# A change to a kernel

A Trainium2 kernel in raw Bass. Each change is traced through the code before it is run; then its result is given, and at the end why.

## The inputs

The reference program's inputs, by name, type and shape:

~~~text
x: float32 [4, 512, 128]
ctx_512: float32 [4, 77, 64]
g_xattn: float32 [4]
g_ffn: float32 [4]
L0_xattn_Wq: float32 [128, 128]
L0_xattn_bq: float32 [128]
L0_xattn_Wk: float32 [64, 128]
L0_xattn_bk: float32 [128]
L0_xattn_Wv: float32 [64, 128]
L0_xattn_bv: float32 [128]
L0_xattn_Wo: float32 [128, 128]
L0_xattn_bo: float32 [128]
L0_ffn_w1: float32 [512, 128]
L0_ffn_b1: float32 [512]
L0_ffn_w2: float32 [128, 512]
L0_ffn_b2: float32 [128]
L0_ffn_gamma: float32 [128]
L0_ffn_beta: float32 [128]
L1_xattn_ln1_g: float32 [128]
L1_xattn_ln1_b: float32 [128]
L1_xattn_ln2_g: float32 [128]
L1_xattn_ln2_b: float32 [128]
L1_xattn_a1_wq: float32 [16, 128, 32]
L1_xattn_a1_wk: float32 [16, 128, 32]
L1_xattn_a1_wv: float32 [16, 128, 32]
L1_xattn_a1_li1_w: float32 [512, 128]
L1_xattn_a1_li1_b: float32 [128]
L1_xattn_a1_lnx_g: float32 [128]
L1_xattn_a1_lnx_b: float32 [128]
L1_xattn_a1_lny_g: float32 [128]
L1_xattn_a1_lny_b: float32 [128]
L1_xattn_a1_ln3_g: float32 [128]
L1_xattn_a1_ln3_b: float32 [128]
L1_xattn_a1_li2_w: float32 [128, 512]
L1_xattn_a1_li2_b: float32 [512]
L1_xattn_a1_li3_w: float32 [512, 128]
L1_xattn_a1_li3_b: float32 [128]
L1_xattn_a2_wq: float32 [16, 128, 32]
L1_xattn_a2_wk: float32 [16, 64, 32]
L1_xattn_a2_wv: float32 [16, 64, 32]
L1_xattn_a2_li1_w: float32 [512, 128]
L1_xattn_a2_li1_b: float32 [128]
L1_xattn_a2_lnx_g: float32 [128]
L1_xattn_a2_lnx_b: float32 [128]
L1_xattn_a2_lny_g: float32 [64]
L1_xattn_a2_lny_b: float32 [64]
L1_xattn_a2_ln3_g: float32 [128]
L1_xattn_a2_ln3_b: float32 [128]
L1_xattn_a2_li2_w: float32 [128, 512]
L1_xattn_a2_li2_b: float32 [512]
L1_xattn_a2_li3_w: float32 [512, 128]
L1_xattn_a2_li3_b: float32 [128]
L1_ffn_Wq: float32 [16, 8, 128]
L1_ffn_bq: float32 [16, 8]
L1_ffn_Wk: float32 [16, 8, 128]
L1_ffn_bk: float32 [16, 8]
L1_ffn_Wv: float32 [16, 8, 128]
L1_ffn_bv: float32 [16, 8]
L1_ffn_We: float32 [8, 128, 128]
L1_ffn_be: float32 [8, 128]
L1_ffn_Wsw: float32 [8, 128]
L1_ffn_bsw: float32 [8]
L1_ffn_gamma: float32 [128]
L1_ffn_beta: float32 [128]
L2_xattn_Wq: float32 [128, 128]
L2_xattn_bq: float32 [128]
L2_xattn_Wk: float32 [64, 128]
L2_xattn_bk: float32 [128]
L2_xattn_Wv: float32 [64, 128]
L2_xattn_bv: float32 [128]
L2_ffn_rW1: float32 [128, 256]
L2_ffn_rb1: float32 [256]
L2_ffn_rW2: float32 [256, 4]
L2_ffn_rb2: float32 [4]
L2_ffn_We1: float32 [4, 128, 512]
L2_ffn_be1: float32 [4, 512]
L2_ffn_We2: float32 [4, 512, 128]
L2_ffn_be2: float32 [4, 128]
L3_xattn_Wq: float32 [128, 128]
L3_xattn_Wkv: float32 [256, 64]
L3_xattn_Wo: float32 [128, 128]
L3_ffn_Wqkv: float32 [384, 128]
L3_ffn_bqkv: float32 [384]
L3_ffn_Wo: float32 [128, 128]
L3_ffn_bo: float32 [128]
L3_ffn_g1: float32 [128]
L3_ffn_be1: float32 [128]
L3_ffn_g2: float32 [128]
L3_ffn_be2: float32 [128]
L3_ffn_Wg: float32 [8, 128]
L3_ffn_W1: float32 [8, 128, 512]
L3_ffn_b1: float32 [8, 512]
L3_ffn_W2: float32 [8, 512, 128]
L3_ffn_b2: float32 [8, 128]
~~~

## The kernel

This version passes the check below. Parts that the changes do not touch are left out, as marked.

~~~python
from contextlib import ExitStack
import concourse.bass as bass
import numpy as np
from concourse import mybir
F32 = mybir.dt.float32
BF16 = mybir.dt.bfloat16
ALU = mybir.AluOpType
ACT = mybir.ActivationFunctionType
AX = mybir.AxisListType
B, S, D = 4, 512, 128
C, KC = 64, 77
HEADS = 16
HID = 512
NT = S // 128
SLOTS = 2
# ... lines 16 to 84 left out
    def did(self, *name):
        self.n += 1
        if name:
            self.table[name] = self.n
        return self.sem, 1
# ... lines 90 to 94 left out
def program(nc, xT, ctxT, const, packs, l2w, w1, w2, out, tables):
    ctx = ExitStack()
    with ctx:
# ... lines 98 to 101 left out
        ps = ctx.enter_context(nc.psum_tensor("ps", [128, 8, 512], F32))
        PSB = [ps[:, b, :] for b in range(8)]
        def lin(u):
            return PSB[u]
        def scb(i):
            return PSB[2 + i]
        def aux(u):
            return PSB[6 + u]
        ncst = sum(n for _, n in CONST)
        cst = sb("cst", [128, ncst])
        K, at = {}, 0
# ... lines 113 to 132 left out
        xs = sb("xs", [128, SLOTS, S])
        xn = sb("xn", [128, SLOTS, S])
        sq = sb("sq", [128, SLOTS, S])
        rs = sb("rs", [128, SLOTS, S])
        x1 = sb("x1", [128, SLOTS, S])
        x2 = sb("x2", [128, SLOTS, S])
# ... lines 139 to 180 left out
        TENSOR = Steps(sem("tensor_steps"), tables[0])
        SCALAR = Steps(sem("scalar_steps"), tables[1])
        VECTOR = Steps(sem("vector_steps"), tables[2])
# ... lines 184 to 186 left out
        U = range(SLOTS)
# ... lines 188 to 309 left out
        def tokens(i):
            return flat[:, 2048 + ROW * i:2048 + ROW * i + ROW] if i < 15 else xs[:, 0, 0:ROW]
# ... lines 312 to 327 left out
        def hidden(k):
            return (x1 if k % 4 < 2 else x2)[:, k % 2, :]
        def answer(k):
            return (part, sq, rs)[k // 8][:, k // 4 % 2, 128 * (k % 4):128 * (k % 4) + 128]
# ... lines 332 to 346 left out
        scores, shares, shares_t = xs[:, 0, :], xs[:, 1, :], spare[:, 0:512]
# ... lines 348 to 357 left out
        def zs(n):
            return (x1 if n < 2 else x2)[:, n % 2, :]
        def squares(n):
            return (sq if n < 2 else part)[:, n % 2, :]
# ... lines 362 to 368 left out
        def _(sp):
# ... lines 370 to 373 left out
            for g in ("l3", "l1", "l1f", "l2"):
# ... lines 375 to 412 left out
        def _(pool):
# ... lines 414 to 450 left out
            with pool.Fori(0, TURNS) as t:
                pool.wait_ge(loaded["l0"], 16)
                pool.tensor_tensor(value_bias[:], K["ident"], W["l0"]["bv"].to_broadcast([128, 128]), ALU.mult)\
                    .then_inc(*POOL.did("l0x", "bias"))
                ones_beside("l0x", None)
# ... lines 456 to 458 left out
                ones_beside("l3x", "l2x y")
# ... lines 460 to 479 left out
                                        None).then_inc(scattered, 16)
            for k in range(TILES):
                pool.wait_ge(*VECTOR["moe answer", k])
                pool.indirect_dma_start(answers, bass.IndirectOffsetOnAxis(ap=token_of(k), axis=0), answer(k), None)\
                    .then_inc(answered, 16)
# ... lines 485 to 500 stand in the diff
                    if h and h[0] == "R":
                        pe.wait_ge(*VECTOR[tag, "max", h[1], h[2]])
                    elif h and h[0] == "turned":
                        pe.wait_ge(*SCALAR[tag, "shift", h[1]])
                    elif h:
                        pe.wait_ge(*SCALAR[tag, "exp", h[1], h[2]])
                def rowscores(u, a):
# ... lines 508 to 510 left out
                    if a == 0:
                        pe.wait_ge(*VECTOR[tag, "kv", u])
# ... lines 513 to 579 left out
                def shares(u):
                    x = 34 + u
                    free_late(x)
                    for hf in (0, 1):
                        pe.wait_ge(*SCALAR[tag, "kept", u, hf])
                        mm = pe.matmul(PSB[cbank(x)], K["swapped"][:, 128 * hf:128 * hf + 128], (xn if hf == 0 else sq)[:, u, :],
# ... lines 586 to 589 left out
                for a in range(8):
                    if a and dh == 8:
                        unread(PSB[0], 1)
                    rowscores(0, a)
                unread(PSB[0], 3)
                turned(0)
                unread(PSB[0], 2)
# ... lines 597 to 611 left out
                if dh == 8:
                    pe.wait_ge(*SCALAR[tag, "kept", 0, 0])
                    unread(PSB[0], 2)
# ... lines 615 to 638 left out
            def attend(project, joined):
# ... lines 640 to 645 left out
                def rowscore(p, c):
# ... lines 647 to 650 left out
                    if i == 0 and c == 0 and p <= 8:
                        pe.wait_ge(*SCALAR["a1 made", min(4 * k + 3, 23) if k < 2 else 23])
                    at = slice(32 * c, 32 * c + 32)
                    pe.matmul(rbank(x), qT[at, u, k, 128 * i:128 * i + 128], keyT(u, k)[at, :], start=True, stop=True,
                              tile_position=(32 * c, 0)).then_inc(*TENSOR.did("a1", "R", p, c))
# ... lines 656 to 663 left out
                def colscore(n, g):
# ... lines 665 to 675 left out
                    else:
                        pe.wait_ge(*SCALAR["a1 made", 23])
# ... lines 678 to 689 left out
                              stop=True, tile_position=(32 * c, 0)).then_inc(*TENSOR.did("a1", "T", n, g))
# ... lines 691 to 705 left out
                    for c in range(4):
                        at = 128 * k + 32 * c
                        mm = pe.matmul(PSB[0][32 * c:32 * c + 32, 0:hi], vals(u, j)[:, at:at + 32], prob(n)[:, c, 0:hi],
                                       start=j == 3, stop=j == 0, tile_position=(0, 32 * c), skip_group_check=True)
                    mm.then_inc(*TENSOR.did("a1", "AV", n))
                for p in range(5):
# ... lines 712 to 717 stand in the diff
                for m in range(34):
                    if m % 4 == 3 and m < 28:
                        turned((m + 1) // 4)
                    for g in range(4):
                        if g == 2 and 1 <= m < 27:
# ... lines 723 to 736 left out
            def attend_past(token_values, logits):
# ... lines 738 to 778 left out
                              stop=True, tile_position=(32 * c, 0)).then_inc(*TENSOR.did("l1f", "T", n, g))
                def suffix(u):
                    pe.wait_ge(*VECTOR["l1f v", u])
                    for j in (3, 2, 1, 0):
                        mm = pe.matmul(PSB[5 - 5 * u][:, 0:128 * (j + 1)], x2[:, u, 128 * j:128 * j + 128],
# ... lines 784 to 832 left out
                for m in range(34):
# ... lines 834 to 852 left out
                    if 26 <= m < 32:
                        unread(PSB[2 if m < 28 else 3], 2)
                return shares
            def linear(tag, w, src, ready, rows=None):
                for u in U:
                    for r in ready(u):
                        pe.wait_ge(*r)
                    pe.matmul(lin(u), w, src(u), start=True, stop=True).then_inc(*TENSOR.did(tag, u))
            def chunks4(tag, w, src, ready, last_reader):
                for u in U:
                    for r in ready(u):
                        pe.wait_ge(*r)
                    for c in range(4):
                        if u:
                            pe.wait_ge(*last_reader(c))
                        pe.matmul(scb(c), w[:, 128 * c:128 * c + 128], src(u), start=True, stop=True)\
                            .then_inc(*TENSOR.did(tag, u, c))
            def reduce4(tag, w, src, ready):
                for u in U:
                    for r in ready(u):
                        pe.wait_ge(*r)
                    for c in range(4):
                        mm = pe.matmul(lin(u), w[:, 128 * c:128 * c + 128], src(u)[:, c, :], start=c == 0, stop=c == 3)
                    mm.then_inc(*TENSOR.did(tag, u))
            def context_kv(tag, wk, wv, src, dh):
                for u in U:
                    for g in range(4 if dh == 32 else 1):
                        pe.matmul(scb(2 * u)[:, KC * g:KC * g + KC], wk[:, 128 * g:128 * g + 128], src[:, u, :],
                                  start=True, stop=True)
                    nv = 512 if dh == 32 else 128
                    mm = pe.matmul(scb(2 * u + 1)[0:KC, 0:nv], src[:, u, :], wv[:, 0:nv], start=True, stop=tag != "l0x")
                    if tag == "l0x":
                        if u == 0:
                            pe.wait_ge(*POOL["l0x", "bias"])
                        mm = pe.matmul(scb(2 * u + 1)[0:KC, 0:nv], K["ones"][:, 0:KC], value_bias[:], start=False, stop=True)
                    mm.then_inc(*TENSOR.did(tag, "kv", u))
            def mlp(tag, w2, w3):
                chunks4(tag + " h", w2, lambda u: xn[:, u, :], lambda u: [VECTOR[tag + " in", u]],
                        lambda c: SCALAR[tag + " gelu", 0, c])
                reduce4(tag + " y", w3, lambda u: hid[u], lambda u: [SCALAR[tag + " gelu", u, 3]])
            def cw_turn(tag, e):
                for u in U:
                    pe.wait_ge(*VECTOR[tag + " cw", u])
                    for i in range(4):
                        mm = pe.transpose(aux(u)[0:e, 128 * i:128 * i + 128], sm(u, 64 + 16 * i, e), ident)
                    mm.then_inc(*TENSOR.did(tag + " cwT", u))
            def experts(tag, E, W1, W2, src):
                def up(n):
                    e, u = n // 2, n % 2
                    for c in range(4):
                        if n:
                            pe.wait_ge(*SCALAR[tag + " act", (n - 1) // 2, (n - 1) % 2, c])
                        mm = pe.matmul(scb(c), W1(e)[:, 128 * c:128 * c + 128], src(u), start=True, stop=True)
# ... lines 906 to 908 left out
                    pe.matmul(aux(u), ident[0:E, e:e + 1].to_broadcast([E, 128]), cwT(u, E),
                              start=True, stop=True).then_inc(*TENSOR.did(tag + " rep", e, u))
                def down(n):
# ... lines 912 to 915 left out
                    for c in range(4):
                        mm = pe.matmul(lin(u), W2(e)[:, 128 * c:128 * c + 128], hid[u][:, c, :], start=c == 0,
# ... lines 918 to 927 left out
            for a in (0, 1):
                pe.wait_ge(*VECTOR["wabs", a])
                pe.matmul(lin(0)[:, a:a + 1], K["ones"], wabs[:, a:a + 1], start=True, stop=True)\
                    .then_inc(*TENSOR.did("wsum", a))
            pe.wait_ge(loaded["ctx"], 16)
            NC = B * KC
            pe.matmul(lin(1)[0:64, 0:NC], K["centre64"][0:64, :], call[:], start=True, stop=True)\
                .then_inc(*TENSOR.did("ctx c"))
            pe.wait_ge(*SCALAR["ctx sq"])
            pe.matmul(aux(1)[0:64, 0:NC], K["mean64"][0:64, :], sq[0:64, 0, 0:NC], start=True, stop=True)\
                .then_inc(*TENSOR.did("ctx v"))
# ... lines 939 to 947 stand in the diff
                for u in U:
                    pe.wait_ge(*VECTOR["l0x res", u])
# ... lines 950 to 956 stand in the diff
                        mm = pe.transpose(auxb[:, 128 * i:128 * i + 128], tq(u)[:, 128 * i:128 * i + 128], identb[:])
                    mm.then_inc(*TENSOR.did("l0f q1T", u))
                for u in U:
                    pe.wait_ge(*(VECTOR if u else SCALAR)["l0f xq", u])
                    for i in range(4):
                        if u:
                            pe.wait_ge(*VECTOR["l0f h", 0, i])
                        pe.matmul(scb(i), xq(u)[:, 128 * i:128 * i + 128], w1q[:], start=True, stop=True)\
                            .then_inc(*TENSOR.did("l0f h", u, i))
                def turned2(u, i):
                    sbb = scb(i).bitcast(BF16)
                    for c in range(4):
                        mm = pe.transpose(sbb[:, 128 * c:128 * c + 128],
                                          tq2(u)[:, 512 * i + 128 * c:512 * i + 128 * c + 128], identb[:])
                    mm.then_inc(*TENSOR.did("l0f q2T", u, i))
                def second(u, i):
                    for c in range(4):
# ... lines 974 to 979 stand in the diff
                pe.wait_ge(*VECTOR["l0f q2", 1])
                for i in range(4):
                    pe.wait_ge(*SCALAR["l0f xq2", 0, i])
                    turned2(1, i)
                    second(0, i)
                for i in range(4):
                    pe.wait_ge(*VECTOR["l0f xq2", 1, i])
                    second(1, i)
                for u in U:
                    pe.wait_ge(*VECTOR["l0f yt", u])
# ... lines 990 to 997 stand in the diff
                    for n in group:
                        kind, u, c = MADE[n]
                        if n in (0, 12):
                            pe.wait_ge(*VECTOR["a1 in", u])
                        if n >= 4:
                            pe.wait_ge(*SCALAR["a1 made", n - 4])
                        if kind == "v":
                            mm = pe.matmul(made_bank(n), x2[:, u, 128 * c:128 * c + 128], w["a1_wv"], start=True, stop=True)
                        else:
                            mm = pe.matmul(made_bank(n), w["a1_w" + kind][:, 128 * c:128 * c + 128],
                                           (xn if kind == "q" else x2)[:, u, :], start=True, stop=True)
                        mm.then_inc(*TENSOR.did("a1 made", n))
                def joined(u):
                    for c in range(4):
                        pe.wait_ge(*VECTOR["a1", "O", u, c])
                        mm = pe.matmul(PSB[2 + u], w["a1_li1"][:, 128 * c:128 * c + 128], qT[:, u, c, :], start=c == 0,
# ... lines 1014 to 1033 stand in the diff
                    pe.wait_ge(*VECTOR["l1f", "n", u])
                    pe.matmul(PSB[6 * u], w["Wq"], x1[:, u, :], start=True, stop=True).then_inc(*TENSOR.did("l1f q", u))
                    pe.matmul(PSB[2 + 5 * u], w["Wk"], x1[:, u, :], start=True, stop=True).then_inc(*TENSOR.did("l1f k", u))
                def token_values(u):
                    for j in range(4):
                        mm = pe.matmul(PSB[5 - 5 * u][:, 128 * j:128 * j + 128], x1[:, u, 128 * j:128 * j + 128], w["Wv"],
# ... lines 1040 to 1044 left out
                def logits(u):
                    pe.wait_ge(*VECTOR["l1f o", u])
                    for i in range(4):
                        mm = pe.matmul(PSB[(1, 7)[u]][:, 16 * i:16 * i + E1], x2[:, u, 128 * i:128 * i + 128], w["Wsw"],
# ... lines 1049 to 1051 left out
                def turned_hot(u):
# ... lines 1053 to 1059 left out
                    counts = aux(u)[:, 0:64].rearrange("p (i e) -> p i e", i=4)[:, :, 0:E1]
# ... lines 1061 to 1063 left out
                    for i in range(4):
                        mm = pe.matmul(aux(u)[:, 64:64 + E1], onesb[:], hot(u)[:, i, :], start=i == 0, stop=i == 3)
# ... lines 1066 to 1074 left out
                def expert(n):
                    u, e = n // E1, n % E1
                    pe.wait_ge(*VECTOR["l1f only", n])
                    mm = pe.matmul(lin(u), w["We"][:, 128 * e:128 * e + 128], only(n), start=e == 0, stop=False)
                    if e == E1 - 1:
                        pe.wait_ge(*SCALAR["l1f hotT wide", u])
                        mm = pe.matmul(lin(u), w["be"][0:E1, :], cwT(u, E1), start=False, stop=True)
                    mm.then_inc(*TENSOR.did("l1f expert", n))
                def gates(u, kept):
# ... lines 1084 to 1088 left out
                    for i in range(4):
                        mm = pe.matmul(aux(u)[:, 128 * i:128 * i + 128], sm(u, at + i, 1).to_broadcast([128, 128]), ident,
# ... lines 1091 to 1096 left out
                for n in range(2 * E1):
                    expert(n)
                    if n + 3 < 2 * E1:
                        if n + 3 == E1:
                            turned_hot(1)
                        chosen(n + 3)
                    if n == 3:
                        logits(1)
                    if n in (7, 12):
# ... lines 1106 to 1116 stand in the diff
                    pe.wait_ge(*VECTOR["l2x", "kv", 1])
                    for i in range(4):
# ... lines 1119 to 1124 stand in the diff
                        mm = pe.transpose(aux(u)[0:KC, 128 * i:128 * i + 128], pX(u)[:, 0, i, :], ident)
                    mm.then_inc(*TENSOR.did("l2x T", u))
                for u in U:
                    pe.wait_ge(*SCALAR["l2x ev", u])
# ... lines 1129 to 1135 stand in the diff
                        pe.wait_ge(*VECTOR["l2f b2"])
                    for c in range(2):
                        mm = pe.matmul(scb(2 * u + c), w["rW1"][:, 128 * c:128 * c + 128], xn[:, u, :], start=True,
                                       stop=True)
                    mm.then_inc(*TENSOR.did("l2f r", u))
                for u in U:
                    pe.wait_ge(*SCALAR["l2f r", u])
                    for i in range(4):
                        for c in range(2):
                            mm = pe.matmul(aux(u)[:, 16 * i:16 * i + E2], hid[u][:, c, 128 * i:128 * i + 128],
                                           w["rW2"][:, E2 * c:E2 * c + E2], start=c == 0, stop=c == 1)
                    mm.then_inc(*TENSOR.did("l2f logits", u))
                pe.wait_ge(l2_loaded, 16)
                def up(n):
                    e, u = n // 2, n % 2
                    for c in range(4):
                        if n:
                            pe.wait_ge(*SCALAR["l2f act", n - 1, c])
                        pe.matmul(scb(c), l2e[:, 512 * e + 128 * c:512 * e + 128 * c + 128], xn[:, u, :], start=True,
                                  stop=True).then_inc(*TENSOR.did("l2f up", n, c))
                def down(n):
                    e, u = n // 2, n % 2
                    pe.wait_ge(*SCALAR["l2f act", n, 3])
                    if e:
                        pe.wait_ge(*VECTOR["l2f out", n - 2])
                    W2 = l2e[:, 512 * (E2 + e):512 * (E2 + e) + 512]
                    for i in range(4):
                        for c in range(4):
                            mm = pe.matmul(lin(u)[:, 128 * i:128 * i + 128], hid[u][:, c, 128 * i:128 * i + 128],
                                           W2[:, 128 * c:128 * c + 128], start=c == 0, stop=c == 3)
                    mm.then_inc(*TENSOR.did("l2f down", n))
                up(0)
                for n in range(2 * E2):
# ... lines 1169 to 1171 left out
                    if n == 2:
                        cw_turn("l2f", E2)
                for u in U:
                    pe.wait_ge(*VECTOR["l2f cwT", u])
                    pe.wait_ge(*VECTOR["l2f out", 2 * E2 - 2 + u])
                    for i in range(4):
                        pe.matmul(aux(u)[:, 128 * i:128 * i + 128], x2[:, u, 128 * i:128 * i + 128], ident, start=True,
                                  stop=False)
                        mm = pe.matmul(aux(u)[:, 128 * i:128 * i + 128], part[0:E2, 0, 0:128],
                                       cwT(u, E2)[:, 128 * i:128 * i + 128], start=False, stop=True)
                    mm.then_inc(*TENSOR.did("l2f sum", u))
# ... lines 1183 to 1192 stand in the diff
                pe.matmul(PSB[b], K["centre"], x_of(b), start=True, stop=True).then_inc(*TENSOR.did("l3f c", b))
            for b in range(B):
                pe.wait_ge(*SCALAR["l3f sq", b])
                pe.matmul(PSB[4 + b], K["mean"], squares(b), start=True, stop=True).then_inc(*TENSOR.did("l3f v", b))
            for n, (kind, b) in enumerate(QKV):
                if n < 4:
# ... lines 1199 to 1242 left out
            def centred2(i):
                pe.wait_ge(*VECTOR["l3f x2", i])
                if i:
                    pe.wait_ge(*VECTOR["l3g n", i - 1])
                pe.matmul(PSB[3], K["centre"], zs(i), start=True, stop=True).then_inc(*TENSOR.did("l3g c", i))
            def meaned2(i):
                pe.wait_ge(*SCALAR["l3g sq", i])
                pe.matmul(PSB[2], K["mean"], squares(i), start=True, stop=True).then_inc(*TENSOR.did("l3g v", i))
# ... lines 1251 to 1332 left out
            def centred(n):
                pe.wait_ge(*VECTOR["z", n])
                pe.matmul(PSB[n], K["centre"], zs(n), start=True, stop=True).then_inc(*TENSOR.did("l3h c", n))
            def meaned(n):
                pe.wait_ge(*SCALAR["l3h sq", n])
                pe.matmul(PSB[4 + n], K["mean"], squares(n), start=True, stop=True).then_inc(*TENSOR.did("l3h v", n))
# ... lines 1339 to 1346 left out
        def _(act):
# ... lines 1348 to 1353 left out
            def norm(tag, twice=False):
                for u in U:
                    act.wait_ge(*TENSOR[tag, "c", u])
                    A(sq[:, u, :], lin(u), ACT.Square).then_inc(*SCALAR.did(tag, "sq", u))
                for u in U:
                    act.wait_ge(*TENSOR[tag, "v", u])
                    A(rs[:, u, :], aux(u), ACT.Ln, bias=K["eps twice"] if twice else eps,
                      scale=1.0 + EPS if twice else 1.0).then_inc(*SCALAR.did())
                    act.wait_ge(*SCALAR.last())
                    A(rs[:, u, :], rs[:, u, :], ACT.Exp, scale=-0.5).then_inc(*SCALAR.did(tag, "rs", u))
            def cross(tag, dh):
# ... lines 1365 to 1376 left out
                def out(u, k):
# ... lines 1378 to 1383 left out
                    if k == 3:
                        A(sq[:, u, :], PSB[1], ACT.Identity).then_inc(*SCALAR.did(tag, "den", u))
# ... lines 1386 to 1389 left out
                def inverse(u):
# ... lines 1391 to 1414 left out
            def attend():
# ... lines 1416 to 1421 left out
                for m in range(34):
# ... lines 1423 to 1434 left out
                    if m >= 4 and m % 4 == 0:
# ... lines 1436 to 1439 left out
                        A(sq[:, Q % 2, :], PSB[1], ACT.Identity).then_inc(*SCALAR.did("a1", "den", Q))
            def attend_past():
                for u in U:
                    act.wait_ge(*TENSOR["l1f", "suffix", u])
                    A(sq[:, u, :], PSB[5 - 5 * u], ACT.Identity).then_inc(*SCALAR.did("l1f", "suffix", u))
# ... lines 1445 to 1464 left out
            def inverse(u):
                act.wait_ge(*TENSOR["l1f", "shares", u])
                A(x2[:, u, :], PSB[(4, 7)[u]], ACT.Ln).then_inc(*SCALAR.did("l1f", "log", u))
                act.wait_ge(*SCALAR["l1f", "log", u])
                A(x2[:, u, :], x2[:, u, :], ACT.Exp, scale=-1.0).then_inc(*SCALAR.did("l1f", "inv", u))
            def mlp(tag, b2):
                gelu_set()
                for u in U:
                    for c in range(4):
                        act.wait_ge(*TENSOR[tag + " h", u, c])
                        A(hid[u][:, c, :], scb(c), ACT.Gelu, bias=b2[:, c:c + 1])\
                            .then_inc(*SCALAR.did(tag + " gelu", u, c))
                exp_set()
            def experts(tag, E, b1, func):
                for n in range(2 * E):
# ... lines 1480 to 1489 left out
                    A(sq[:, u, :], aux(u), ACT.Identity).then_inc(*SCALAR.did(tag + " rep", e, u))
# ... lines 1491 to 1501 left out
            A(sq[0:64, 0, 0:NC], lin(1)[0:64, 0:NC], ACT.Square).then_inc(*SCALAR.did("ctx sq"))
            act.wait_ge(*TENSOR["ctx v"])
            A(rs[0:64, 0, 0:NC], aux(1)[0:64, 0:NC], ACT.Ln, bias=eps[0:64, :]).then_inc(*SCALAR.did())
# ... lines 1505 to 1509 left out
            with act.Fori(0, TURNS) as t:
# ... lines 1511 to 1514 left out
                act.wait_ge(*VECTOR["l0f a", "offset"])
# ... lines 1516 to 1519 left out
                act.wait_ge(*VECTOR["l0f rounded", 50, 0])
# ... lines 1521 to 1523 left out
                A(xq(0), aux(0).bitcast(BF16)[:, 0:512], ACT.Identity).then_inc(*SCALAR.did("l0f xq", 0))
                for u in U:
                    act.wait_ge(*VECTOR["l0f h", u, 3])
                    A(hid[u], hid[u], ACT.Gelu).then_inc(*SCALAR.did("l0f gelu", u))
                exp_set()
                act.wait_ge(*VECTOR["l0f inverse", 60, 0])
                for i in range(4):
                    ins = A(hid[0][:, i, :], hid[0][:, i, :], ACT.Identity, bias=K["magic"], scale=sm(0, 64 + i, 1))
                ins.then_inc(*SCALAR.did("l0f rounded", 0))
                act.wait_ge(*SCALAR["l0f rounded", 0])
# ... lines 1534 to 1540 left out
                for n, (kind, u, c) in enumerate(MADE):
                    act.wait_ge(*TENSOR["a1 made", n])
                    to = qT[:, u, c, :] if kind == "q" else keyT(u, c) if kind == "k" else vals(u, c)
                    A(to, made_bank(n), ACT.Identity, scale=32 ** -0.5 if kind == "q" else 1.0)\
                        .then_inc(*SCALAR.did("a1 made", n))
                attend()
                act.wait_ge(loaded["l1"], 16)
# ... lines 1548 to 1575 left out
                for u in U:
                    act.wait_ge(*TENSOR["l1f kept", u])
                    A(sq[:, u, :], aux(u), ACT.Identity).then_inc(*SCALAR.did("l1f kept", u))
                norm("l1g")
                norm("l2x")
                for u in U:
                    act.wait_ge(*VECTOR["l2x sub", u])
                    A(pX(u)[:, 0], pX(u)[:, 0], ACT.Exp).then_inc(*SCALAR.did("l2x exp", u))
                for u in U:
                    act.wait_ge(*TENSOR["l2x T", u])
                    A(sq[0:KC, u, :], aux(u)[0:KC, :], ACT.Identity).then_inc(*SCALAR.did("l2x ev", u))
# ... lines 1587 to 1589 left out
                for u in U:
                    act.wait_ge(*TENSOR["l2f r", u])
                    for c in range(2):
                        ins = A(hid[u][:, c, :], scb(2 * u + c), ACT.Gelu, bias=W["l2"]["rb1"][:, c:c + 1])
                    ins.then_inc(*SCALAR.did("l2f r", u))
                def hidden_values(n):
                    e, u = n // 2, n % 2
                    act.wait_ge(*TENSOR["l2f down", n - 2] if e else TENSOR["l2f logits", u])
                    for c in range(4):
                        act.wait_ge(*TENSOR["l2f up", n, c])
                        A(hid[u][:, c, :], scb(c), ACT.Gelu, bias=W["l2"]["be1"][:, 4 * e + c:4 * e + c + 1])\
                            .then_inc(*SCALAR.did("l2f act", n, c))
# ... lines 1602 to 1604 left out
                for u in U:
                    act.wait_ge(*VECTOR["l2f sub", u])
                    A(lg(u, E2), lg(u, E2), ACT.Exp).then_inc(*SCALAR.did("l2f e", u))
# ... lines 1608 to 1615 left out
            for b in range(B):
                act.wait_ge(*TENSOR["l3f c", b])
                A(squares(b), PSB[b], ACT.Square).then_inc(*SCALAR.did("l3f sq", b))
# ... lines 1619 to 1639 left out
            def norm2(i):
                act.wait_ge(*TENSOR["l3g c", i])
                A(squares(i), PSB[3], ACT.Square).then_inc(*SCALAR.did("l3g sq", i))
# ... lines 1643 to 1674 left out
            for n in range(B):
                act.wait_ge(*TENSOR["l3h c", n])
                A(squares(n), PSB[n], ACT.Square).then_inc(*SCALAR.did("l3h sq", n))
# ... lines 1678 to 1682 left out
        def _(v):
# ... lines 1684 to 1686 left out
            def norm(tag, dst):
                for u in U:
                    v.wait_ge(*SCALAR[tag, "rs", u])
                    v.tensor_tensor(dst(u), lin(u), rs[:, u, :], ALU.mult).then_inc(*VECTOR.did(tag, "n", u))
            def affine(name, dst, src, g, b):
                for u in U:
                    v.wait_ge(*VECTOR.last())
                    v.tensor_scalar(dst(u), src(u), g, b, ALU.mult, ALU.add).then_inc(*VECTOR.did(name, u))
# ... lines 1695 to 1700 left out
            def context_kv(tag, bk, dh):
                for u in U:
                    v.wait_ge(*TENSOR[tag, "kv", u])
# ... lines 1704 to 1720 left out
                    last.then_inc(*VECTOR.did(tag, "kv", u))
# ... lines 1722 to 1724 left out
            def cross(tag, dh):
# ... lines 1726 to 1740 left out
                def inverse(u):
                    v.wait_ge(*SCALAR[tag, "den", u])
                    v.reciprocal(rs[:, u, :], sq[:, u, :]).then_inc(*VECTOR.did(tag, "inv", u))
# ... lines 1744 to 1776 left out
            def attend(residual_of):
# ... lines 1778 to 1793 left out
                def inverse(Q, lo, hi):
# ... lines 1795 to 1801 left out
                        v.tensor_tensor(own, own, rs[:, Q % 2, :], ALU.mult).then_inc(*VECTOR.did("a1", "O", Q // 4, Q % 4))
# ... lines 1803 to 1814 left out
            def attend_past(token_values, route, only_of):
# ... lines 1816 to 1852 left out
                    v.tensor_copy(by_eight(xn[:, u, :]), eightfold(sm(u, 64, 64))).then_inc(*VECTOR.did("l1f", "e0", u))
# ... lines 1854 to 1856 left out
                    v.tensor_copy(by_eight(counted(u)), eightfold(sm(u, 128, 64))).then_inc(*VECTOR.did("l1f", "e0 rest", u))
                def later_values(u):
                    v.wait_ge(*TENSOR["l1f", "e0", u])
                    v.wait_ge(*SCALAR["l1f", "suffix", u])
                    v.tensor_tensor(sq[:, u, :], sq[:, u, :], PSB[1 + u], ALU.mult).then_inc(*VECTOR.did("l1f", "later", u))
# ... lines 1862 to 1871 left out
                    v.tensor_scalar(x2[:, u, :], sq[:, u, :], W["l1f"]["bv"], None, ALU.add)\
# ... lines 1873 to 1907 left out
            def cw_turned(tag, e):
                for u in U:
                    v.wait_ge(*TENSOR[tag + " cwT", u])
                    v.tensor_copy(cwT(u, e), aux(u)[0:e, :]).then_inc(*VECTOR.did(tag + " cwT", u))
# ... lines 1912 to 1924 left out
            def token_norm(tag, src):
# ... lines 1926 to 1938 left out
                v.scalar_tensor_tensor(sm(1, 40, 4), sm(1, 32, 8).rearrange("p (a b) -> p a b", b=2)[:, :, 0], -1.0, sm(1, 44, 4),
                                       ALU.mult, ALU.mult).then_inc(*VECTOR.did(tag, "offset"))
            def quantise(name, u, src, dst, mw, at):
# ... lines 1942 to 1953 left out
                last.then_inc(*VECTOR.did("l0f rounded", at, u))
                if u:
                    v.wait_ge(*VECTOR["l0f rounded", at, u])
                    v.tensor_scalar(dst, src, MAGIC, None, ALU.subtract).then_inc(*VECTOR.did(name, u))
# ... lines 1958 to 1976 left out
            v.tensor_copy(beforeb[:], K["before"])
# ... lines 1978 to 1982 left out
            with v.Fori(0, TURNS) as t:
                for u in U:
                    v.tensor_copy(cs[:, u, :], call[:, bass.ds((t * SLOTS + u) * KC, KC)])
                    v.tensor_copy(xs[:, u, :], xall[:, bass.ds((t * SLOTS + u) * S, S)])\
                        .then_inc(*VECTOR.did("begin", u))
                context_kv("l0x", W["l0"]["bk"], 8)
                norm("l0x", lambda u: xn[:, u, :])
                for u in U:
                    v.wait_ge(*TENSOR["l0x q", u])
                    v.tensor_scalar(qT[:, u, 0, :], lin(u), W["l0"]["bq"], 8 ** -0.5, ALU.add, ALU.mult)\
                        .then_inc(*VECTOR.did("l0x", "q", u))
                cross("l0x", 8)
                v.wait_ge(gated, 1)
                for u in U:
                    v.wait_ge(*TENSOR["l0x y", u])
# ... lines 1998 to 2010 left out
                v.tensor_copy(xq(1), aux(1).bitcast(BF16)[:, 0:512]).then_inc(*VECTOR.did("l0f xq", 1))
# ... lines 2012 to 2016 left out
                for u in U:
                    v.wait_ge(*SCALAR["l0f gelu", u])
# ... lines 2019 to 2037 left out
                v.wait_ge(loaded["l1"], 16)
                for u in U:
                    v.tensor_scalar(cn[:, u, :], cnorm[:, bass.ds((t * SLOTS + u) * KC, KC)], W["l1"]["a2_lny_g"],
                                    W["l1"]["a2_lny_b"], ALU.mult, ALU.add).then_inc(*VECTOR.did())
# ... lines 2042 to 2046 left out
                def joined(u):
                    v.wait_ge(*TENSOR["a1 li1", u])
                    v.scalar_tensor_tensor(x2[:, u, :], PSB[2 + u], W["l1"]["a1_li1_b"], x1[:, u, :], ALU.add, ALU.add)\
                        .then_inc(*VECTOR.did("a1 x2", u))
# ... lines 2051 to 2053 left out
                for u in U:
                    v.wait_ge(*TENSOR["a1m y", u])
                    chain(v.scalar_tensor_tensor(x2[:, u, :], lin(u), w["a1_li3_b"], x2[:, u, :], ALU.add, ALU.add))
                    v.tensor_tensor(x1[:, u, :], x1[:, u, :], x2[:, u, :], ALU.add).then_inc(*VECTOR.did("a1 x1", u))
# ... lines 2058 to 2062 left out
                for u in U:
                    for c in range(4):
                        v.wait_ge(*TENSOR["a2 q", u, c])
                        v.tensor_scalar(qT[:, u, c, :], scb(c), 32 ** -0.5, None, ALU.mult)\
                            .then_inc(*VECTOR.did("a2 q", u, c))
# ... lines 2068 to 2070 left out
                for u in U:
                    v.wait_ge(*TENSOR["a2 li1", u])
                    v.scalar_tensor_tensor(x2[:, u, :], lin(u), w["a2_li1_b"], x1[:, u, :], ALU.add, ALU.add)\
                        .then_inc(*VECTOR.did("a2 x2", u))
# ... lines 2075 to 2084 left out
                v.wait_ge(*TENSOR["a2", "turned", 1])
# ... lines 2086 to 2130 left out
                def only_of(n):
# ... lines 2132 to 2134 left out
                    v.tensor_tensor(only(n), x2[:, n // E1, :], PSB[3 + n % 3], ALU.mult).then_inc(*VECTOR.did("l1f only", n))
                def passed(u):
                    v.wait_ge(*TENSOR["l1f dropped", u])
                    chain(v.tensor_tensor(part[:, u, :], x2[:, u, :], aux(u), ALU.mult))
                    v.tensor_tensor(part[:, u, :], part[:, u, :], x1[:, u, :], ALU.add).then_inc(*VECTOR.did("l1f passed", u))
                def mixed(u):
# ... lines 2141 to 2144 left out
                    v.tensor_tensor(x2[:, u, :], x2[:, u, :], part[:, u, :], ALU.add).then_inc(*VECTOR.did("l1f x2", u))
# ... lines 2146 to 2160 left out
                for u in U:
                    v.wait_ge(*VECTOR["l1g aff", u])
# ... lines 2163 to 2167 left out
                for u in U:
                    v.wait_ge(*TENSOR["l2x q", u])
                    v.tensor_scalar(qT[:, u, 0, :], lin(u), w["bq"], None, ALU.add).then_inc(*VECTOR.did("l2x q", u))
                for u in U:
                    v.wait_ge(*TENSOR["l2x S", u])
                    softmax_sub(scb(u)[:, 0:4 * KC].rearrange("p (j k) -> p j k", j=4), pX(u)[:, 0], sm(u, 0, 4), 2)\
                        .then_inc(*VECTOR.did("l2x sub", u))
                for u in U:
                    v.wait_ge(*SCALAR["l2x exp", u])
# ... lines 2177 to 2179 left out
                    v.tensor_tensor(pX(u)[:, 0], pX(u)[:, 0], bc(s, KC), ALU.mult).then_inc(*VECTOR.did("l2x nrm", u))
                for u in U:
                    v.wait_ge(*TENSOR["l2x y", u])
                    residual("l2x res", u, lin(u), 2, w["bv"])
                v.wait_ge(*TENSOR["l2f b2"])
                v.tensor_copy(part[0:E2, 0, 0:128], scb(3)[0:E2, 0:128]).then_inc(*VECTOR.did("l2f b2"))
                norm("l2f", lambda u: xn[:, u, :])
                for u in U:
                    v.wait_ge(*TENSOR["l2f logits", u])
# ... lines 2189 to 2196 left out
                    v.tensor_tensor(hv, hv, h2, ALU.add).then_inc(*VECTOR.did("l2f sub", u))
                for u in U:
                    v.wait_ge(*SCALAR["l2f e", u])
# ... lines 2200 to 2203 left out
                    v.tensor_tensor(view(u, 64, E2), lgv, hv, ALU.mult).then_inc(*VECTOR.did("l2f cw", u))
                v.wait_ge(*VECTOR.last())
                def weighed(n):
                    e, u = n // 2, n % 2
                    v.wait_ge(*TENSOR["l2f down", n])
                    if e:
                        v.wait_ge(*VECTOR["l2f out", n - 2])
# ... lines 2211 to 2214 left out
                    last.then_inc(*VECTOR.did("l2f out", n))
# ... lines 2216 to 2219 left out
                for u in U:
                    v.wait_ge(*TENSOR["l2f sum", u])
# ... lines 2222 to 2224 left out
                for u in U:
                    v.wait_ge(*TENSOR["l3x q", u])
                    v.tensor_scalar(qT[:, u, 0, :], lin(u), 8 ** -0.5, None, ALU.mult)\
                        .then_inc(*VECTOR.did("l3x", "q", u))
                cross("l3x", 8)
                for u in U:
                    v.wait_ge(*TENSOR["l3x y", u])
# ... lines 2232 to 2286 left out
            def attended(i):
                v.wait_ge(*TENSOR["l3f y", i])
                v.scalar_tensor_tensor(zs(i), PSB[2], w["bo"], zs(i), ALU.add, ALU.add).then_inc(*VECTOR.did("l3f x2", i))
# ... lines 2290 to 2462 left out
~~~

## The check

Each version is built for the chip and then run in the instruction-level simulator with its race detector on. The run must end, and the outputs must be finite and agree with the reference within bounds. A version can fail by a data race, a semaphore race, a deadlock, NaN or inf, wrong values, a read of memory that it has not written, or a refusal by the build. The simulator fills memory that was never written with NaN and refuses most reads of bytes that still belong to an earlier tile.

## Change 1, to the kernel above

~~~diff
--- before.py
+++ after.py
@@ -485,16 +485,22 @@
         @block.tensor
         def _(pe):
             ident = K["ident"]
-            def norm(tag, src, ready, dim=128):
-                for u in U:
-                    pe.wait_ge(*ready(u))
-                    pe.matmul(lin(u), K["centre"], src(u), start=True, stop=True).then_inc(*TENSOR.did(tag, "c", u))
-                for u in U:
-                    pe.wait_ge(*SCALAR[tag, "sq", u])
-                    pe.matmul(aux(u), K["mean"], sq[:, u, :], start=True, stop=True).then_inc(*TENSOR.did(tag, "v", u))
             def unread(bank, n):
                 for _ in range(n):
                     pe.matmul(bank, identb[:], w1q[:], start=True, stop=True)
+            def norm(tag, src, ready, behind, late=0):
+                for u in U:
+                    pe.wait_ge(*ready(u))
+                    pe.matmul(lin(u), K["centre"], src(u), start=True, stop=True).then_inc(*TENSOR.did(tag, "c", u))
+                for u in U:
+                    pe.wait_ge(*SCALAR[tag, "sq", u])
+                    pe.matmul(aux(u), K["mean"], sq[:, u, :], start=True, stop=True).then_inc(*TENSOR.did(tag, "v", u))
+                if tag in ("l0x", "l2x", "l3x", "l1c"):
+                    pe.wait_ge(*VECTOR["a2" if tag == "l1c" else tag, "kv", 0])
+                unread(scb(0), behind)
+                if late:
+                    pe.wait_ge(*VECTOR[tag, "n", 0])
+                    unread(scb(0), late)
             def cross(tag, dh):
                 def free(x):
                     h = cbefore(dh, x)
@@ -712,6 +718,8 @@
                     project(range(max(0, 5 * p - 1), 5 * p + 4))
                     for c in range(4):
                         rowscore(p, c)
+                pe.wait_ge(*SCALAR["a1 made", 20])
+                unread(PSB[0], 7)
                 turned(0)
                 for c in range(4):
                     rowscore(5, c)
@@ -939,9 +947,10 @@
             end_turn(pe, TENSOR, 1)
             pe.wait_ge(loaded["l0"], 16)
             with pe.Fori(0, TURNS) as t:
+                unread(lin(0), 4)
                 pe.wait_ge(*VECTOR["begin", 1])
                 context_kv("l0x", W["l0"]["Wk"], W["l0"]["Wv"], cs, 8)
-                norm("l0x", lambda u: xs[:, u, :], lambda u: VECTOR["begin", u])
+                norm("l0x", lambda u: xs[:, u, :], lambda u: VECTOR["begin", u], 4)
                 linear("l0x q", W["l0"]["Wq"], lambda u: xn[:, u, :], lambda u: [VECTOR["l0x", "n", u]])
                 cross("l0x", 8)
                 linear("l0x y", W["l0"]["Wo"], lambda u: xn[:, u, :], lambda u: [VECTOR["l0x", "o", u]])
@@ -950,7 +959,14 @@
                     for i in range(4):
                         mm = pe.transpose(aux(u)[:, 128 * i:128 * i + 128], xs[:, u, 128 * i:128 * i + 128], ident)
                     mm.then_inc(*TENSOR.did("l0f xt", u))
-                for u in U:
+                unread(scb(3), 6)
+                pe.wait_ge(*VECTOR["l0f a", "offset"])
+                unread(scb(3), 6)
+                pe.wait_ge(*VECTOR["l0f inverse", 50, 0])
+                unread(scb(3), 6)
+                for u in U:
+                    if u:
+                        unread(scb(3), 6)
                     pe.wait_ge(*(VECTOR if u else SCALAR)["l0f q1", u])
                     auxb = aux(u).bitcast(BF16)
                     for i in range(4):
@@ -974,6 +990,11 @@
                         mm = pe.matmul(lin(u)[:, 128 * i:128 * i + 128], xq2(u)[:, c, 128 * i:128 * i + 128],
                                        w2q[:, c, :], start=c == 0, stop=c == 3)
                     mm.then_inc(*TENSOR.did("l0f y", u, i))
+                for moment in (SCALAR["l0f gelu", 0], SCALAR["l0f gelu", 1], VECTOR["l0f inverse", 60, 1]):
+                    pe.wait_ge(*moment)
+                    unread(aux(0), 7)
+                pe.wait_ge(*SCALAR["l0f rounded", 0])
+                unread(aux(0), 6)
                 pe.wait_ge(*SCALAR["l0f q2", 0])
                 for i in range(4):
                     turned2(0, i)
@@ -990,8 +1011,8 @@
                     for i in range(4):
                         mm = pe.transpose(aux(u)[:, 128 * i:128 * i + 128], xn[:, u, 128 * i:128 * i + 128], ident)
                     mm.then_inc(*TENSOR.did("l0f yT", u))
-                norm("l1o", lambda u: xs[:, u, :], lambda u: VECTOR["l0f res", u])
-                norm("l1b", lambda u: x1[:, u, :], lambda u: VECTOR["l1 x1", u])
+                norm("l1o", lambda u: xs[:, u, :], lambda u: VECTOR["l0f res", u], 8)
+                norm("l1b", lambda u: x1[:, u, :], lambda u: VECTOR["l1 x1", u], 8, 5)
                 w = W["l1"]
                 pe.wait_ge(loaded["l1"], 16)
                 def project(group):
@@ -1014,20 +1035,20 @@
                                        stop=c == 3)
                     mm.then_inc(*TENSOR.did("a1 li1", u))
                 attend(project, joined)
-                norm("a1n3", lambda u: x2[:, u, :], lambda u: VECTOR["a1 x2", u])
+                norm("a1n3", lambda u: x2[:, u, :], lambda u: VECTOR["a1 x2", u], 8)
                 mlp("a1m", w["a1_li2"], w["a1_li3"])
                 context_kv("a2", w["a2_wk"], w["a2_wv"], cn, 32)
-                norm("l1c", lambda u: x1[:, u, :], lambda u: VECTOR["a1 x1", u])
-                norm("l1d", lambda u: x1[:, u, :], lambda u: VECTOR["l1c x1", u])
+                norm("l1c", lambda u: x1[:, u, :], lambda u: VECTOR["a1 x1", u], 8)
+                norm("l1d", lambda u: x1[:, u, :], lambda u: VECTOR["l1c x1", u], 8)
                 pe.wait_ge(*VECTOR["a2", "kv", 1])
                 chunks4("a2 q", w["a2_wq"], lambda u: xn[:, u, :], lambda u: [VECTOR["a2 in", u]],
                         lambda c: VECTOR["a2 q", 0, c])
                 cross("a2", 32)
                 reduce4("a2 li1", w["a2_li1"], lambda u: qT[:, u, :, :],
                         lambda u: [SCALAR["a2", "o", 1, 3], VECTOR["a2", "O", u, 3]])
-                norm("a2n3", lambda u: x2[:, u, :], lambda u: VECTOR["a2 x2", u])
+                norm("a2n3", lambda u: x2[:, u, :], lambda u: VECTOR["a2 x2", u], 8)
                 mlp("a2m", w["a2_li2"], w["a2_li3"])
-                norm("l1f", lambda u: xs[:, u, :], lambda u: VECTOR["l1 res", u])
+                norm("l1f", lambda u: xs[:, u, :], lambda u: VECTOR["l1 res", u], 3)
                 w = W["l1f"]
                 pe.wait_ge(loaded["l1f"], 16)
                 for u in U:
@@ -1106,11 +1127,12 @@
                         gates(n // 12, True)
                     if n in (9, 14):
                         gates(n // 14, False)
-                norm("l1g", lambda u: x2[:, u, :], lambda u: VECTOR["l1f x2", u])
+                norm("l1g", lambda u: x2[:, u, :], lambda u: VECTOR["l1f x2", u], 0)
                 w = W["l2"]
                 pe.wait_ge(loaded["l2"], 16)
+                unread(scb(0), 6)
                 context_kv("l2x", w["Wk"], w["Wv"], cs, 8)
-                norm("l2x", lambda u: xs[:, u, :], lambda u: VECTOR["l1f res", u])
+                norm("l2x", lambda u: xs[:, u, :], lambda u: VECTOR["l1f res", u], 4)
                 linear("l2x q", w["Wq"], lambda u: xn[:, u, :], lambda u: [VECTOR["l2x", "n", u]])
                 for u in U:
                     pe.wait_ge(*VECTOR["l2x q", u])
@@ -1119,6 +1141,7 @@
                         mm = pe.matmul(scb(u)[:, KC * i:KC * i + KC], qT[:, u, 0, 128 * i:128 * i + 128],
                                        kt[:, u, 0, :], start=True, stop=True)
                     mm.then_inc(*TENSOR.did("l2x S", u))
+                unread(lin(0), 6)
                 for u in U:
                     pe.wait_ge(*VECTOR["l2x nrm", u])
                     for i in range(4):
@@ -1129,7 +1152,7 @@
                     pe.matmul(lin(u), vx[:, u, 0:128], sq[0:KC, u, :], start=True, stop=True)\
                         .then_inc(*TENSOR.did("l2x y", u))
                 pe.transpose(scb(3)[0:E2, 0:128], w["be2"], ident).then_inc(*TENSOR.did("l2f b2"))
-                norm("l2f", lambda u: xs[:, u, :], lambda u: VECTOR["l2x res", u])
+                norm("l2f", lambda u: xs[:, u, :], lambda u: VECTOR["l2x res", u], 4)
                 for u in U:
                     pe.wait_ge(*VECTOR["l2f", "n", u])
                     if u:
@@ -1183,10 +1206,11 @@
                 w = W["l3"]
                 pe.wait_ge(loaded["l3"], 16)
                 context_kv("l3x", w["Wk"], w["Wv"], cs, 8)
-                norm("l3x", lambda u: xs[:, u, :], lambda u: VECTOR["l2f res", u])
+                norm("l3x", lambda u: xs[:, u, :], lambda u: VECTOR["l2f res", u], 4)
                 linear("l3x q", w["Wq"], lambda u: xn[:, u, :], lambda u: [VECTOR["l3x", "n", u]])
                 cross("l3x", 8)
                 linear("l3x y", w["Wo"], lambda u: xn[:, u, :], lambda u: [VECTOR["l3x", "o", u]])
+                unread(scb(3), 6)
                 end_turn(pe, TENSOR, t + 2)
             w = W["l3"]
             for b in range(B):
~~~

### Trace

1. The hunks in order.
- `norm` takes `behind` and `late` in place of `dim`. It adds a wait on `VECTOR[..., "kv", 0]` for four tags, and `unread(scb(0), behind)` on PSB[2]. `unread` moves above it.
- `attend`: wait `SCALAR["a1 made", 20]`, then seven writes to PSB[0].
- Turn start: four writes to `lin(0)`, PSB[0], before the `begin` wait; `norm("l0x", ..., 4)`.
- l0f: groups of six on `scb(3)`, PSB[5], with waits on `"l0f a","offset"` and `"l0f inverse",50,0`.
- l0f second half: three waits each followed by seven writes to `aux(0)`, PSB[6], then `"l0f rounded",0` and six more.
- Counts for l1o, l1b (with late 5), a1n3, l1c, l1d, a2n3, l1f, l1g (0), l2x, l2f, l3x.
- Six on `scb(0)` before the l2x context, six on `lin(0)` after l2x S, six on `scb(3)` at the turn's end.

2. Operands of the added matmul: `pe.matmul(bank, identb[:], w1q[:], start=True, stop=True)`. It fills one bank with 512 fp32 columns, the limit of one matmul. The passing code issues it with the same operands onto PSB[0], 2 and 3. Its output is never consumed. The danger is therefore a live value in the bank, an open group, or another engine on that bank. The Trainium skill's page on PSUM says that a TensorE write beside a VectorE or ScalarE access of one bank and quadrant collides even on different bytes, so each bank needs all its readers finished.

3. Are identb and w1q written when the turn-start `unread` runs? For later turns, yes. For turn 0 the call follows `end_turn(pe, TENSOR, 1)` and the wait on `loaded["l0"]`. The writes of w1q and the body of `end_turn` are left out. `wsum` is computed before the loop, which fits quantised weights made before it. The printed lines show no missing order.

4. PSB[0] at turn start. For later turns its last user is `linear("l3x y", ...)` into lin(0), read by VectorE in the l3x residual. Does that read finish before PE passes `end_turn(pe, TENSOR, t + 2)`? The table restarts each turn (`VECTOR["begin", 1]` is a fixed number inside `Fori`), so step semaphores must be reset with all engines met. That makes `end_turn` a rendezvous; its lines are left out, so this closes by inference only. This is the least well covered access.

5. l0x norm. `context_kv` writes u=0 into scb(0), scb(1) (PSB[2], PSB[3]) and u=1 into PSB[4], PSB[5]. The new wait is `VECTOR["l0x","kv",0]`, incremented by `last.then_inc(*VECTOR.did(tag, "kv", u))` after reads of PSB[2] and PSB[3]. The writes go only to PSB[2], so u=1's unread banks are untouched. VectorE does `context_kv("l0x", ...)` before `norm("l0x", ...)`, and both its inputs were issued by PE before the wait. The wait is met.

6. Can the l1c wait close a cycle? PE order: a2 kv matmuls, l1c `c`, l1c `v`, wait `VECTOR["a2","kv",0]`, then l1d. A cycle needs VectorE to read a2 kv only after l1d's result. The lines placing that call are left out. If it stands before norm l1c, or between l1c and l1d, every input is already issued. l0x puts the context before the norm, and PE issues the a2 context before l1c. No printed line gives a cycle, so a little risk stays. For l1d, the earlier kv 0 wait still covers PSB[2].

7. l2x and l3x norms. The matmuls `v` for both u precede the wait, so either VectorE order of kv and `n` can proceed. l2x S overwrites scb(1) only after `VECTOR["l2x","kv",1]`, unchanged.

8. l1o and l1b. The last reader of scb(0) is `"l0f xq2", 1, 0`, on which PE waits before `second(1, 0)`. l1b's late wait is `VECTOR["l1b","n",0]`, from `did(tag, "n", u)`. It depends on the `v` for u=0, issued before, and ScalarE's `rs`. No cycle; PSB[2] stays idle.

9. a1n3: `joined(u)` writes PSB[2 + u], and VectorE reads it in the instruction that increments `"a1 x2", u`. `ready(u)` waits for both before the filler. a2n3: reduce4 waits for the final O of both slots, and those outputs consume what is left in the cross banks. l1f: `mlp` waits for `"a2m gelu", u, 3`, after scb(0)'s gelu on the ScalarE queue. These close.

10. attend. At p = 4, `project(range(19, 24))` issues made 19 to 23, so made 20 is issued before the wait on it. ScalarE's made loop needs only TENSOR made steps. Is PSB[0] also the bank of made 21, 22 or 23? `if n >= 4: pe.wait_ge(*SCALAR["a1 made", n - 4])` shows a period of four banks, so if PSB[0] is in the cycle at 20's place, made 20 is its last user. `made_bank` itself is left out; the chosen number matches n % 4 == 0.

11. l0f first half, PSB[5]. The first filler stands after `VECTOR["l0x res", u]` for both u, which follows the cross output and thus its score banks. Token statistics read aux(u), PSB[6] and PSB[7]. The next writer of scb(3) is PE's own l0f h. `"l0f a","offset"` is awaited by ScalarE too. Is `"inverse",50,0` ahead of what PE must still give? q1T follows q1, which follows rounding at 50 and its scale; no PE output after xt is needed. That closes.

12. l0f second half, PSB[6]. q1T for u=0 in aux(0) is read by `A(xq(0), aux(0).bitcast(BF16)...)`, and PE waited for `SCALAR["l0f xq", 0]` before h. gelu 0 and 1 need `VECTOR["l0f h", u, 3]`, whose eight matmuls are issued. Inverse 60 and rounded 0 follow on the same data, before q2T. aux(0) is next written by PE's yT. No cycle, no reader.

13. l2x fillers. The one before `context_kv` writes PSB[2] exactly where the next PE instruction writes it too, so the order is already needed there. After S, lin(0) was last read by `"l2x q", 0`, awaited in the S loop. In l2f, scb(0) was last read by `"l2x sub", 0`; `"l2x nrm", 0` was awaited. The be2 transpose sits in scb(3), PSB[5], not PSB[2].

14. The last filler on PSB[5] follows l3x y, which waits for `"l3x o", u`. It has no increment, but the next access to PSB[5] is PE's context_kv or an l3f matmul, and the Trainium skill's TensorE page states that matmuls start and complete in program order. Readers wait on those later increments.

15. Open groups: at none of these points is an accumulation open in the written bank; the l0f y groups on lin start after the aux fillers, and attention values start after PSB[0]'s filler. Every visible `norm` call passes the now required `behind`.

16. Weighing: no printed line shows a fault. The riskiest are the PSB[0] writes before `begin`, closed by `end_turn(pe, TENSOR, t + 2)` as a rendezvous, and the l1c wait, closed by PE issuing a2 kv beforehand. The forecast is that the version passes, with the left-out `end_turn`, `made_bank` and VectorE order as the remaining doubt.

Verdict before the run: it passes the check (chance of passing: 83 in 100).

### Result

The version passed the check. It also gave the right result on a Trainium2 chip.

## Why change 1 passed

A near version failed with a data race:

~~~text
PsumBankConflict: PSUM bank conflict (core 0): PE WRITE(ps) and the earlier DVE READ(ps) both use PSUM bank 5, partitions 0-31, and nothing orders them: the earlier instruction is DVE instruction #38 and engine PE is only synchronized with DVE instructions through #22.
Prior Instruction I-7378 : DVE TensorCopy out=[dt.float32@vx_set+920:[[1024, 77], [32, 4], [1, 8]]] in=[dt.float32@ps_set+2584:[[4096, 77], [32, 4], [1, 8]]]  update:S[vector_steps]++1
[cut]
~~~

From that version to this one:

~~~diff
--- before.py
+++ after.py
@@ -496,8 +496,10 @@
                     pe.wait_ge(*SCALAR[tag, "sq", u])
                     pe.matmul(aux(u), K["mean"], sq[:, u, :], start=True, stop=True).then_inc(*TENSOR.did(tag, "v", u))
-                unread(scb(3), behind)
+                if tag in ("l0x", "l2x", "l3x", "l1c"):
+                    pe.wait_ge(*VECTOR["a2" if tag == "l1c" else tag, "kv", 0])
+                unread(scb(0), behind)
                 if late:
                     pe.wait_ge(*VECTOR[tag, "n", 0])
-                    unread(scb(3), late)
+                    unread(scb(0), late)
             def cross(tag, dh):
                 def free(x):
@@ -1129,6 +1131,6 @@
                 w = W["l2"]
                 pe.wait_ge(loaded["l2"], 16)
+                unread(scb(0), 6)
                 context_kv("l2x", w["Wk"], w["Wv"], cs, 8)
-                unread(lin(0), 7)
                 norm("l2x", lambda u: xs[:, u, :], lambda u: VECTOR["l1f res", u], 4)
                 linear("l2x q", w["Wq"], lambda u: xn[:, u, :], lambda u: [VECTOR["l2x", "n", u]])
~~~

The easiest place to break is the filler inside `norm`, which follows `context_kv` for l0x, l1c, l2x and l3x. `context_kv` leaves keys for slot u in `scb(2 * u)` and values in `scb(2 * u + 1)`, and VectorE copies them out later. The `c` and `v` matmuls use `lin(u)` and `aux(u)`, so their waits need not cover those copies.

The near version wrote `scb(3)`, which is `PSB[5]`. Its message shows the pair: a VectorE copy from `ps_set+2584`, and 2584 = 5 × 512 + 24, over 77 partitions (`KC`). That is the value copy of slot 1. PE was synchronized with VectorE only through #22, while the copy is #38. Which of the four calls collided is not printed; l0x is likely.

This version writes `scb(0)`, bank 2, which holds slot 0's keys, and first waits on `VECTOR[..., "kv", 0]`, whose increment comes with slot 0's last copy. Slot 1's banks 4 and 5 are not touched.

The deciding rule is in the message: a PE write and a VectorE read of one bank and quadrant must be ordered. The Trainium skill's page on PSUM agrees, calling such an overlap a hardware collision. The moved l2x filler is not what the message names.

The trace in hindsight. The forecast was right. Step 5 decided it: the filler moves only into PSB[2], and `VECTOR["l0x","kv",0]` follows slot 0's copies. Step 4 (`end_turn` as a rendezvous), step 3 (writes of `w1q`), step 6 (place of the a2 copies on VectorE), steps 8 and 9 (last readers of the cross and l0f banks) and step 10 (`made_bank`) rested on left-out lines. The pass settles them for the check: the l1c wait closes no cycle, and no race was found on PSB[0]. The chip run gave the right result as well. Step 4 called the turn start the least well covered access and step 16 counted it among the riskiest, whereas the near version broke at the filler in `norm`; step 5 had closed that place correctly.

To carry over. When dummy matmuls are added to keep TensorE busy, find for each target bank the last VectorE or ScalarE reader still outstanding, and check that a TensorE wait covers that reader before the write. Inside a shared helper, do this for every caller that leaves unread results in that bank.
